# Decoder layer: rescheduling of Pool constant setup, the residual load and scratch-row zeroing across the two attention pipelines

A Trainium2 kernel in raw Bass, reviewed for correctness before it was run.

## The reference

~~~python
import numpy as np
import jax
import jax.numpy as jnp
def _softmax(x, axis=-1):
    return jax.nn.softmax(x, axis=axis)
def _gelu(x):
    return jax.nn.gelu(x, approximate=True)
def _silu(x):
    return jax.nn.silu(x)
def _sigmoid(x):
    return jax.nn.sigmoid(x)
def _layernorm(x, axis=-1, eps=1e-05):
    m = jnp.mean(x, axis=axis, keepdims=True)
    v = jnp.var(x, axis=axis, keepdims=True)
    return (x - m) / jnp.sqrt(v + eps)
def _scatter_add(tgt, idx, src, axis=0):
    return tgt.at[idx].add(src)
def _segment_sum(src, seg, n):
    return jax.ops.segment_sum(src, seg, n)
kernel_name = 'mk_decoder_postln_d1_seqx_r8_be0e35'
def setup_inputs(seed: int=0):
    np.random.seed(seed)
    _w = jnp.asarray
    def _rec_inputs():
        import jax
        import jax.numpy as jnp
        _rk = jax.random.key(seed)
        x = -0.0002928 + 1 * jax.random.normal(jax.random.fold_in(_rk, 1), (16, 256, 128), jnp.float32)
        _lenS = 256 - jax.random.randint(jax.random.fold_in(_rk, 7), (16,), 0, max(1, 256 // 4) + 1, jnp.int32)
        _lenS2 = 64 - jax.random.randint(jax.random.fold_in(_rk, 8), (16,), 0, max(1, 64 // 4) + 1, jnp.int32)
        _ctx_512P = jax.random.normal(jax.random.fold_in(_rk, 11), (16, 16, 64), jnp.float32)
        _ctx_512c = jax.random.dirichlet(jax.random.fold_in(_rk, 511), 0.3 * jnp.ones((16,), jnp.float32), (16, 64))
        _ctx_512t = jnp.einsum('bsk,bkd->bsd', _ctx_512c, _ctx_512P)
        _ctx_512t = _ctx_512t * jax.lax.rsqrt(jnp.mean(jnp.square(_ctx_512t)) + 1e-12) * 0.953939
        ctx_512 = 0.00222621 + 0.99962 * (_ctx_512t + 0.3 * jax.random.normal(jax.random.fold_in(_rk, 611), (16, 64, 64), jnp.float32))
        return (x, ctx_512)
    x, ctx_512 = _rec_inputs()
    def _L0_attn_setup():
        import jax, jax.numpy as jnp
        import numpy as np
        EMB = 128
        HEADS = 16
        HEAD_DIM = EMB // HEADS
        B, S = (2, 256)
        key = jax.random.key(seed)
        k1, k2, k3 = jax.random.split(key, 3)
        scale = 0.02
        return {'x': jax.random.normal(k1, (B, S, EMB), dtype=jnp.float32), 'W_qkv': jax.random.normal(k2, (3 * EMB, EMB), dtype=jnp.float32) * scale, 'b_qkv': jnp.zeros((3 * EMB,), dtype=jnp.float32), 'W_out': jax.random.normal(k3, (EMB, EMB), dtype=jnp.float32) * scale, 'b_out': jnp.zeros((EMB,), dtype=jnp.float32)}
    _L0_attn_all = _L0_attn_setup()
    _L0_attn_in = {k: v for k, v in _L0_attn_all.items() if k in ('W_qkv', 'b_qkv', 'W_out', 'b_out')}
    del _L0_attn_all
    def _L0_xattn_setup():
        import jax, jax.numpy as jnp
        import numpy as np
        B, T, TC, C, CC, H = (2, 256, 64, 128, 64, 16)
        D = C // H
        def _heads(t):
            b, l, _ = t.shape
            return t.reshape(b, l, H, D).transpose(0, 2, 1, 3)
        key = jax.random.key(seed)
        ks = jax.random.split(key, 18)
        w = lambda k, i, o: jax.random.normal(k, (i, o), jnp.float32) / np.sqrt(i).astype(np.float32)
        return {'x': jax.random.normal(ks[0], (B, T, C), jnp.float32), 'cross_input': jax.random.normal(ks[1], (B, TC, CC), jnp.float32), 'Wk': w(ks[2], C, C), 'bk': jnp.zeros((C,), jnp.float32), 'Wq': w(ks[3], C, C), 'bq': jnp.zeros((C,), jnp.float32), 'Wv': w(ks[4], C, C), 'bv': jnp.zeros((C,), jnp.float32), 'Wck': w(ks[5], CC, C), 'bck': jnp.zeros((C,), jnp.float32), 'Wcq': w(ks[6], C, C), 'bcq': jnp.zeros((C,), jnp.float32), 'Wcv': w(ks[7], CC, C), 'bcv': jnp.zeros((C,), jnp.float32), 'Wp': w(ks[8], C, C), 'bp': jnp.zeros((C,), jnp.float32)}
    _L0_xattn_all = _L0_xattn_setup()
    _L0_xattn_in = {k: v for k, v in _L0_xattn_all.items() if k in ('Wk', 'bk', 'Wq', 'bq', 'Wv', 'bv', 'Wck', 'bck', 'Wcq', 'bcq', 'Wcv', 'bcv', 'Wp', 'bp')}
    del _L0_xattn_all
    def _L0_ffn_setup():
        import jax, jax.numpy as jnp
        import numpy as np
        TOP_K = 2
        key = jax.random.key(seed)
        k1, k2, k3, k4 = jax.random.split(key, 4)
        B, S, H, F, E = (2, 256, 128, 352, 8)
        hidden_states = jax.random.normal(k1, (B, S, H), dtype=jnp.float32)
        wqkv = jax.random.normal(k2, (3 * E, H), dtype=jnp.float32) * 0.02
        w1 = jax.random.normal(k3, (E, 2 * F, H), dtype=jnp.float32) * 0.02
        w2 = jax.random.normal(k4, (E, H, F), dtype=jnp.float32) * 0.02
        return {'hidden_states': hidden_states, 'wqkv': wqkv, 'w1': w1, 'w2': w2}
    _L0_ffn_all = _L0_ffn_setup()
    _L0_ffn_in = {k: v for k, v in _L0_ffn_all.items() if k in ('wqkv', 'w1', 'w2')}
    del _L0_ffn_all
    return {'x': x, 'ctx_512': ctx_512, 'L0_attn_W_qkv': _L0_attn_in['W_qkv'], 'L0_attn_b_qkv': _L0_attn_in['b_qkv'], 'L0_attn_W_out': _L0_attn_in['W_out'], 'L0_attn_b_out': _L0_attn_in['b_out'], 'L0_xattn_Wk': _L0_xattn_in['Wk'], 'L0_xattn_bk': _L0_xattn_in['bk'], 'L0_xattn_Wq': _L0_xattn_in['Wq'], 'L0_xattn_bq': _L0_xattn_in['bq'], 'L0_xattn_Wv': _L0_xattn_in['Wv'], 'L0_xattn_bv': _L0_xattn_in['bv'], 'L0_xattn_Wck': _L0_xattn_in['Wck'], 'L0_xattn_bck': _L0_xattn_in['bck'], 'L0_xattn_Wcq': _L0_xattn_in['Wcq'], 'L0_xattn_bcq': _L0_xattn_in['bcq'], 'L0_xattn_Wcv': _L0_xattn_in['Wcv'], 'L0_xattn_bcv': _L0_xattn_in['bcv'], 'L0_xattn_Wp': _L0_xattn_in['Wp'], 'L0_xattn_bp': _L0_xattn_in['bp'], 'L0_ffn_wqkv': _L0_ffn_in['wqkv'], 'L0_ffn_w1': _L0_ffn_in['w1'], 'L0_ffn_w2': _L0_ffn_in['w2']}
def reference(x, ctx_512, L0_attn_W_qkv, L0_attn_b_qkv, L0_attn_W_out, L0_attn_b_out, L0_xattn_Wk, L0_xattn_bk, L0_xattn_Wq, L0_xattn_bq, L0_xattn_Wv, L0_xattn_bv, L0_xattn_Wck, L0_xattn_bck, L0_xattn_Wcq, L0_xattn_bcq, L0_xattn_Wcv, L0_xattn_bcv, L0_xattn_Wp, L0_xattn_bp, L0_ffn_wqkv, L0_ffn_w1, L0_ffn_w2):
    import jax
    import jax.numpy as jnp
    def _L0_attn_ref(x, W_qkv, b_qkv, W_out, b_out):
        import jax, jax.numpy as jnp
        import numpy as np
        EMB = 128
        HEADS = 16
        HEAD_DIM = EMB // HEADS
        B, S = (2, 256)
        b = x.shape[0]
        qkv = jnp.einsum('bse,fe->bsf', x, W_qkv) + b_qkv
        qkv = qkv.reshape(b, HEADS, -1, 3 * HEAD_DIM)
        q, k, v = jnp.split(qkv, 3, axis=-1)
        score = jnp.einsum('bhqd,bhkd->bhqk', q, k) / np.sqrt(HEAD_DIM).astype(np.float32)
        weights = jax.nn.softmax(score, axis=-1)
        context = jnp.einsum('bhqk,bhkd->bhqd', weights, v)
        context = jnp.transpose(context, (0, 2, 1, 3)).reshape(b, -1, EMB)
        out = jnp.einsum('bse,fe->bsf', context, W_out) + b_out
        return out
    def _L0_xattn_ref(x, cross_input, Wk, bk, Wq, bq, Wv, bv, Wck, bck, Wcq, bcq, Wcv, bcv, Wp, bp):
        import jax, jax.numpy as jnp
        import numpy as np
        B, T, TC, C, CC, H = (2, 256, 64, 128, 64, 16)
        D = C // H
        def _heads(t):
            b, l, _ = t.shape
            return t.reshape(b, l, H, D).transpose(0, 2, 1, 3)
        scale = np.float32(1.0 / np.sqrt(D))
        q = _heads(x @ Wq + bq)
        k = _heads(x @ Wk + bk)
        v = _heads(x @ Wv + bv)
        att = jnp.einsum('bhqd,bhkd->bhqk', q, k) * scale
        causal = jnp.tril(jnp.ones((T, T), bool))
        att = jnp.where(causal[None, None], att, -jnp.inf)
        y = jnp.einsum('bhqk,bhkd->bhqd', jax.nn.softmax(att, axis=-1), v)
        qc = _heads(x @ Wcq + bcq)
        kc = _heads(cross_input @ Wck + bck)
        vc = _heads(cross_input @ Wcv + bcv)
        attc = jnp.einsum('bhqd,bhkd->bhqk', qc, kc) * scale
        y = y + jnp.einsum('bhqk,bhkd->bhqd', jax.nn.softmax(attc, axis=-1), vc)
        y = y.transpose(0, 2, 1, 3).reshape(x.shape[0], T, C)
        return y @ Wp + bp
    def _L0_ffn_ref(hidden_states, wqkv, w1, w2):
        import jax, jax.numpy as jnp
        import numpy as np
        TOP_K = 2
        b, s, h = hidden_states.shape
        E = w1.shape[0]
        mixed = hidden_states @ wqkv.T
        q, k, v = jnp.split(mixed, 3, axis=-1)
        q = q.astype(jnp.float32)
        k = k.astype(jnp.float32)
        v = v.astype(jnp.float32)
        attn = jax.nn.softmax(q[..., :, None] * k[..., None, :], axis=-1)
        logits = jnp.einsum('bsej,bsj->bse', attn, v).reshape(-1, E)
        top_logits, idx = jax.lax.top_k(logits, TOP_K)
        scores = jax.nn.softmax(top_logits.astype(jnp.float32), axis=-1).astype(hidden_states.dtype)
        N = b * s
        x = hidden_states.reshape(N, h)
        token_ids = jnp.repeat(jnp.arange(N), TOP_K)
        expert_ids = idx.reshape(-1)
        x_rep = x[token_ids]
        out = jnp.zeros_like(x_rep)
        for e in range(E):
            h1 = x_rep @ w1[e].T
            a, g = jnp.split(h1, 2, axis=-1)
            he = jax.nn.silu(a) * g @ w2[e].T
            out = out + jnp.where((expert_ids == e)[:, None], he, jnp.zeros((), out.dtype))
        out = out * scores.reshape(-1, 1)
        combined = out.reshape(N, TOP_K, h).sum(axis=1)
        return combined.reshape(b, s, h)
    x = _layernorm(x + _L0_attn_ref(x, L0_attn_W_qkv, L0_attn_b_qkv, L0_attn_W_out, L0_attn_b_out), axis=-1)
    x = _layernorm(x + _L0_xattn_ref(x, ctx_512, L0_xattn_Wk, L0_xattn_bk, L0_xattn_Wq, L0_xattn_bq, L0_xattn_Wv, L0_xattn_bv, L0_xattn_Wck, L0_xattn_bck, L0_xattn_Wcq, L0_xattn_bcq, L0_xattn_Wcv, L0_xattn_bcv, L0_xattn_Wp, L0_xattn_bp), axis=-1)
    x = _layernorm(x + _L0_ffn_ref(x, L0_ffn_wqkv, L0_ffn_w1, L0_ffn_w2), axis=-1)
    return x
_drawn_inputs = setup_inputs
def setup_inputs(seed=0):
    import zlib
    import numpy as np
    out = dict(_drawn_inputs(seed))
    spreads = {'L0_attn_b_qkv': (0.0, 0.8),
     'L0_attn_b_out': (0.0, 0.1),
     'L0_xattn_bk': (0.0, 0.8),
     'L0_xattn_bq': (0.0, 0.476),
     'L0_xattn_bv': (0.0, 0.1),
     'L0_xattn_bck': (0.0, 0.8),
     'L0_xattn_bcq': (0.0, 0.378),
     'L0_xattn_bcv': (0.0, 0.1),
     'L0_xattn_bp': (0.0, 0.1)}
    factors = {'L0_attn_W_qkv': 8.0,
     'L0_attn_W_out': 8.0,
     'L0_ffn_wqkv': 8.0,
     'L0_ffn_w1': 8.0,
     'L0_ffn_w2': 8.0}
    for name, (base, spread) in spreads.items():
        noise = np.random.default_rng([zlib.crc32(name.encode()), seed]).standard_normal(out[name].shape)
        drawn = base * np.exp(spread * noise) if base else spread * noise
        out[name] = jnp.asarray(drawn.astype(out[name].dtype))
    for name, factor in factors.items():
        out[name] = (out[name] * factor).astype(out[name].dtype)
    return out
~~~

## The kernel before

This version passed the check below.

Parts that the change does not touch are left out, as marked.

~~~python
from contextlib import ExitStack
import numpy as np
import concourse.bass as bass
from concourse import mybir
F32, BF16, I32, U32 = mybir.dt.float32, mybir.dt.bfloat16, mybir.dt.int32, mybir.dt.uint32
ALU = mybir.AluOpType
ACT = mybir.ActivationFunctionType
AX = mybir.AxisListType
def decoder_layer(nc, x, ctx_in, aW, ab, aWo, abo, W, rwqkv, w1, w2, out):
    B, T, C = x.shape
    H, D = 16, C // 16
    NT = T // 128
    SCALE = float(1.0 / np.sqrt(np.float32(D)))
    EPS = 1e-5
    KS, MROW = 96, 96
    NBUF = 3
    es = ExitStack()
    with es:
        def sb(name, shape, dt=F32):
            return es.enter_context(nc.sbuf_tensor(name, shape, dt))
        def sem(name):
            return es.enter_context(nc.semaphore(name))
        X = sb("X", [128, B * NT, C])
# ... lines 24 to 33 left out
        WTA = part(arena1, 512)
# ... lines 35 to 41 left out
        M = part(arena1, NT * H).rearrange("p (a b) -> p a b", b=H)
# ... lines 43 to 52 left out
        P = [arenaP[:, 4 * T * i:4 * T * (i + 1)].rearrange("p (a b c) -> p a b c", a=2, b=2) for i in range(5)]
        TK = ctx_in.shape[1]
        CK = ctx_in.shape[2]
# ... lines 56 to 89 left out
        FF = F2 // 2
        KF = (128, 128, FF - 256)
        NC = 8
        WAVES = (18, 14)
        TOP = 2
        G4 = 4
        BLOCKS = [-(-(TOP * n + E_ - 1) // G4) * G4 for n in WAVES]
        NTT = B * NT
        NBK = sum(BLOCKS)
# ... lines 99 to 101 left out
        NW = max(WAVES)
        NK = NTT // 2
        NCH = 24
# ... lines 105 to 113 left out
        A = part(arena1, NW * 64).rearrange("p (t a b) -> p t a b", a=8, b=8)
        G = part(arena1, NW * 32, BF16).rearrange("p (t a b) -> p t a b", a=8, b=8)
        EQ = part(arena1, NW * 32, BF16).rearrange("p (t a b) -> p t a b", a=8, b=8)
# ... lines 117 to 130 left out
        ZEROS = [(w, lo, min(lo + 16, BLOCKS[w])) for w in range(2) for lo in range(0, BLOCKS[w], 16)]
        wrr = sb("wrr", [24, C])
        wrT = sb("wrT", [C, 24])
        LT = sb("LT", [128, 8, 8])
# ... lines 135 to 164 left out
        xs = [nc.dram_tensor(f"xs{w}", (128 * BLOCKS[w], C), F32, kind="Internal").ap() for w in range(2)]
        ys = [nc.dram_tensor(f"ys{w}", (128 * BLOCKS[w], C), F32, kind="Internal").ap() for w in range(2)]
        scr_qkc = nc.dram_tensor("scr_qkc", (9, 128, T), BF16, kind="Internal").ap()
        scr_kc = nc.dram_tensor("scr_kc", (3, B, 128, TK), BF16, kind="Internal").ap()
        scr_vc = nc.dram_tensor("scr_vc", (B * TK, C), F32, kind="Internal").ap()
# ... lines 170 to 179 left out
        scr_qk = nc.dram_tensor("scr_qk", (6, 128, T), BF16, kind="Internal").ap()
        scr_v = nc.dram_tensor("scr_v", (16, T, D), F32, kind="Internal").ap()
        PS = es.enter_context(nc.psum_tensor("PS", [128, 8 * 512], F32))
# ... lines 183 to 185 left out
        AUX = PS[:, 512 * 7:512 * 8]
        BK = [PS[:, 512 * i:512 * i + 512] for i in range(8)]
# ... lines 188 to 284 left out
        f_const = sem("f_const")
        f_zero = sem("f_zero")
        r_chain = sem("r_chain")
        r_exp = sem("r_exp")
# ... lines 289 to 356 left out
        S_SLOTS = {4: ("SA", 0, 2), 5: ("SA", 2, 4), 6: ("SA", 4, 6), 7: ("SA", 6, 8),
# ... lines 358 to 360 left out
        LAG = dict(ranges)
        UNITS = ([((17, 5 + e // 2), "w2", e, 0) for e in range(8)]
                 + [((18, i), "w1", (6, 7, 0, 1)[i // 2], i % 2) for i in range(8)]
                 + [((19, i), "w1", 2 + i // 2, i % 2) for i in range(8)])
        ROUTE = ((14, 0), (14, 1), (14, 3), (14, 4), (14, 6), (14, 7), (14, 8), (14, 9), (15, 0), (15, 2), (15, 5))
# ... lines 366 to 370 left out
        def _(pe):
# ... lines 372 to 377 left out
            WV = WTA[:, 0:384].rearrange("p (j x) -> p j x", x=24)[:, :, 16:24]
# ... lines 379 to 697 left out
            pe.wait_ge(c_ot_sb, 2 * B)
            pe.wait_ge(f_w_sb, len(UNITS))
            pe.wait_ge(c_p_sb, 10 * B)
            pe.wait_ge(mx_sb, B - 1)
# ... lines 702 to 877 left out
        def _(dve):
            dve.memset(zrow[:], 0.0).then_inc(f_zero, 1)
            dve.wait_ge(wTA_ps, 1)
            dve.tensor_copy(WTA[:], AUX).then_inc(wTA_sb, 1)
# ... lines 882 to 884 left out
            ONES = float(np.frombuffer(bytes((0x80, 0x3F)) * 2, np.float32)[0])
# ... lines 886 to 1211 left out
                if k >= 2:
                    dve.wait_ge(g_out[k % 2], 16 * (k // 2))
                for t in range(2):
                    dve.tensor_scalar(yo[k % 2][:, t, :], acc[k % 2][:, t, :], mv4[k % 2][:, t, 0:1], rs4[k % 2][:, t:t + 1],
                                      ALU.subtract, ALU.mult).then_inc(g_yo, 1)
            def copy_xT(g, p):
                dve.wait_ge(b_xT_ps, count(g + 1))
                dve.wait_ge(b_h_ps, count(g * 4 - 4))
                dve.tensor_copy(xbT[p][:].rearrange("p a b -> p (a b)"), BK[7]).then_inc(b_xT_sb, 1)
            def copy_y(j, u, h, p):
                dve.wait_ge(b_y_ps, count(j + 1))
                if u == 0:
                    dve.wait_ge(b_y_out[p], count(h * 16))
                dve.tensor_copy(ysb[p][:, u, :], BK[6][:, 0:128]).then_inc(b_y_sb, 1)
            def step(g, h, p, more=True):
                for u in range(4):
                    j = g * 4 + u
                    dve.wait_ge(b_sa, count(j + 1))
                    dve.wait_ge(b_heT_ps, count(j - 1))
                    dve.tensor_tensor(he[u % 2][:], sa[u % 2][:], BK[2 + u % 2][:, 0:FF], ALU.mult).then_inc(b_he, 1)
                    if u >= 2:
                        copy_y(j - 2, u - 2, h, p)
                    elif not (isinstance(j, int) and j < 2):
                        copy_y(j - 2, u + 2, h, 1 - p)
                    if u == 1 and more:
                        copy_xT(g + 1, 1 - p)
                    if isinstance(g, int) and (g, u) == (0, 2):
                        dve.wait_ge(rxT_ps, B)
                        dve.wait_ge(mx_ps, B - 1)
                        dve.tensor_copy(rxT, AUX[:, 256:512]).then_inc(rxT_sb, 1)
                    if isinstance(g, int) and g < 4:
                        for piece in ROUTE1.get((g, u), ()):
                            route(1, piece)
                        if (g, u) == (3, 3):
                            place_rows(1)
                    if isinstance(g, int) and g >= NG - 5:
                        k = 2 * (g - (NG - 5)) + u // 2
                        if u % 2 == 0 and k < WAVES[0] // 2:
                            combine(k)
                        if u % 2 == 1 and 0 < k <= WAVES[0] // 2:
                            finish(k - 1)
            copy_xT(0, 0)
            for g in range(4):
                step(g, g // 2, g % 2)
            span(dve, 4, NG - 5, step)
            for g in range(NG - 5, NG - 1):
                step(g, g // 2, g % 2)
            step(NG - 1, NG // 2 - 1, 1, more=False)
            copy_y(NBK - 2, 2, 0, 1)
            copy_y(NBK - 1, 3, 0, 1)
            for k in range(WAVES[0] // 2, NK):
                combine(k)
                if k > WAVES[0] // 2:
                    finish(k - 1)
            finish(NK - 1)
        @block.gpsimd
        def _(pool):
            pool.memset(ident[:], 0.0).then_inc(ident_ok, 1)
            pool.wait_ge(ident_ok, 1)
            pool.affine_select(out=ident[:], in_=ident[:], compare_op=ALU.not_equal, fill=1.0, base=0, pattern=[[-1, 128]],
                               channel_multiplier=1).then_inc(ident_ok, 1)
            def clear(k):
                pool.memset(Qs[k][0:96, :].bitcast(F32), 0.0).then_inc(zero_ok[k], 1)
                pool.memset(Vp[k][:], 0.0).then_inc(vp_ok[k], 1)
                pool.wait_ge(vp_ok[k], 1)
                v = Vp[k][:].rearrange("p t (m g) x -> p (t m) g x", g=2)
                for g in range(2):
                    pool.memset(v[:, :, g, 16 + g:17 + g], 1.0).then_inc(vp_ok[k], 1)
            def clear_cross():
                for k in range(NBUF):
                    pool.memset(Qcs[k][0:96, :].bitcast(F32), 0.0).then_inc(zeroc_ok, 1)
                    pool.memset(Kcs[k][0:96, :], 0.0).then_inc(zeroc_ok, 1)
                    pool.memset(VCp[k][:], 0.0).then_inc(vcp_ok, 1)
            def masks():
                pool.wait_ge(ident_ok, 2)
                pool.memset(maskq[:], 0.0).then_inc(mask_ok, 1)
                pool.memset(maskk[:], 0.0).then_inc(mask_ok, 1)
                pool.wait_ge(mask_ok, 2)
                for m, sign in ((maskq, 1), (maskk, -1)):
                    pool.affine_select(out=m[:], in_=m[:], compare_op=ALU.is_ge, fill=-1e38, base=0, pattern=[[-sign, 128]],
                                       channel_multiplier=sign).then_inc(mask_ok, 1)
                pool.tensor_copy(identb[:], ident[:]).then_inc(mask_ok, 1)
                pool.memset(half[:], -0.5).then_inc(mask_ok, 1)
            def constants():
                pool.memset(onesb[:], 1.0).then_inc(f_const, 1)
                pool.memset(trib[:], 1.0).then_inc(f_const, 1)
                pool.memset(LT[:], 1.0).then_inc(f_const, 1)
                pool.iota(iota_i[:], [[1, 64]], base=0, channel_multiplier=0).then_inc(f_const, 1)
                pool.wait_ge(f_const, 4)
                pool.affine_select(out=trib[:], in_=trib[:], compare_op=ALU.is_ge, fill=0.0, base=-1, pattern=[[1, 128]],
                                   channel_multiplier=-1).then_inc(f_const, 1)
                pool.affine_select(out=LT[:], in_=LT[:], compare_op=ALU.is_ge, fill=0.0, base=-1, pattern=[[1, 8], [-1, 8]],
                                   channel_multiplier=0).then_inc(f_const, 1)
                pool.tensor_copy(iota[:], iota_i[:]).then_inc(f_const, 1)
                pool.wait_ge(f_const, 7)
                pool.tensor_scalar(iota128[:], iota[:, 0:32], 128.0, None, ALU.mult).then_inc(f_const, 1)
            clear(0)
            pool.wait_ge(cA_in, 64)
            def step(t, u, on):
                if "E" in on:
                    b = t - 4
                    pool.wait_ge(r_sb, count(b))
                    pool.tensor_tensor(xb[:], X[:, bass.ds(b * 2, 2), :] if not isinstance(b, int) else X[:, 2 * b:2 * b + 2, :],
                                       boA[:].unsqueeze(1).to_broadcast((128, 2, C)), ALU.add).then_inc(xb_sb, 1)
                if "P" in on:
                    pool.wait_ge(qk_sb, count(t * 2 + 2))
                    pool.wait_ge(parts_out, count(t * 16))
                    settle(pool)
                    pool.tensor_copy(parts[:, 0:6:3, :], qk32[:]).then_inc(split, 1)
                    pool.wait_ge(split, count(t * 4 + 1))
                    pool.tensor_tensor(res[:], qk32[:], parts[:, 0:6:3, :], ALU.subtract).then_inc(split, 1)
                    pool.wait_ge(split, count(t * 4 + 2))
                    settle(pool)
                    pool.tensor_copy(parts[:, 1:6:3, :], res[:]).then_inc(split, 1)
                    pool.wait_ge(split, count(t * 4 + 3))
                    pool.tensor_tensor(parts[:, 2:6:3, :], res[:], parts[:, 1:6:3, :], ALU.subtract).then_inc(split, 1)
                if "E" in on:
                    b = t - 4
                    pool.wait_ge(mv_sb, count(b * 2 + 2))
                    pool.wait_ge(rstd_sb, count(b))
                    settle(pool)
                    pool.tensor_scalar(ve[:], mv[:, :, 1], EPS, None, ALU.add).then_inc(ve_sb, 1)
                    pool.wait_ge(ve_sb, count(b + 1))
                    pool.wait_ge(x1_sb, count(b * 2))
                    pool.tensor_tensor(rstd[:], ve[:], half[:], ALU.pow).then_inc(rstd_sb, 1)
                if isinstance(t, int) and t in (1, 2):
                    clear(t)
                if isinstance(t, int) and t == 3:
                    clear_cross()
                    masks()
                if isinstance(t, int) and t == 4:
                    constants()
                if isinstance(t, int) and t == 3:
                    for i in range(4):
                        pool.wait_ge(x_in[i], 16)
            SENT0 = {(15, 1): (0, 5), (16, 0): (5, 9), (16, 1): (9, 16), (17, 0): (16, 21), (17, 1): (21, 26), (18, 0): (26, 31), (18, 1): (31, 36)}
            def send(w, lo, hi):
                for n in range(lo, hi):
                    t, k = T0[w] + n // TOP, n % TOP
                    pool.indirect_dma_start(xs[w], bass.IndirectOffsetOnAxis(ap=slot_u[:, k, t:t + 1], axis=0), X[:, t, :], None).then_inc(x_sent[w], 16)
            def step2(t, u, on):
                if "P" in on:
                    pool.wait_ge(x1_sb, count(t * 2 + 2)) if isinstance(t, int) else None
                    pool.wait_ge(c_xT_ps, count(t))
                    settle(pool)
                    src = X[:, 2 * t:2 * t + 2, :] if isinstance(t, int) else X[:, bass.ds(t * 2, 2), :]
                    pool.tensor_copy(x2in[:], src).then_inc(c_x2in, 1)
                if "E" in on:
                    b = t - 4
                    pool.wait_ge(c_r_sb, count(b))
                    pool.tensor_tensor(xb[:], X[:, bass.ds(b * 2, 2), :] if not isinstance(b, int) else X[:, 2 * b:2 * b + 2, :],
                                       bpx[:].unsqueeze(1).to_broadcast((128, 2, C)), ALU.add).then_inc(c_xb_sb, 1)
                if "L" in on:
                    b = t - 1
                    pool.wait_ge(c_v_sb, count(b + 1))
                    pool.wait_ge(c_pv_ps, count(b * 6 - 12))
                    settle(pool)
                    vd = Vp[(u - 1) % 3][:].rearrange("p t (m g) x -> p (t m) g x", g=2)
                    vs = vsb[:].rearrange("p t (m g d) -> p (t m) g d", g=2, d=D)
                    for g in range(2):
                        pool.tensor_copy(vd[:, :, g, 8 * g:8 * g + 8], vs[:, :, g, :]).then_inc(c_vp_sb, 1)
                if "P" in on:
                    p3 = parts3[:].rearrange("p (g a) t -> p g a t", a=3)
                    pool.wait_ge(c_qk_sb, count(t * 2 + 2))
                    pool.wait_ge(c_qc_sb, count(t + 1))
                    pool.wait_ge(c_parts_out, count(t * 16))
                    settle(pool)
                    pool.tensor_copy(p3[:, :, 0, :], qkc32[:]).then_inc(c_split, 1)
                    pool.wait_ge(c_split, count(t * 4 + 1))
                    pool.tensor_tensor(res3[:], qkc32[:], p3[:, :, 0, :], ALU.subtract).then_inc(c_split, 1)
                    pool.wait_ge(c_split, count(t * 4 + 2))
                    settle(pool)
                    pool.tensor_copy(p3[:, :, 1, :], res3[:]).then_inc(c_split, 1)
                    pool.wait_ge(c_split, count(t * 4 + 3))
                    pool.tensor_tensor(p3[:, :, 2, :], res3[:], p3[:, :, 1, :], ALU.subtract).then_inc(c_split, 1)
                if isinstance(t, int) and (t, 0) in SENT0:
                    send(0, *SENT0[t, 0])
                if "E" in on:
                    b = t - 4
                    pool.wait_ge(c_mv_sb, count(b * 2 + 2))
                    pool.wait_ge(c_rstd_sb, count(b))
                    settle(pool)
                    pool.tensor_scalar(ve[:], mv[:, :, 1], EPS, None, ALU.add).then_inc(c_ve_sb, 1)
                    pool.wait_ge(c_ve_sb, count(b + 1))
                    pool.wait_ge(x2_sb, count(b * 2))
                    pool.tensor_tensor(rstd[:], ve[:], half[:], ALU.pow).then_inc(c_rstd_sb, 1)
                if isinstance(t, int) and (t, 1) in SENT0:
                    if t == 15:
                        pool.wait_ge(r_slots, 1)
                        pool.wait_ge(zeroed, 16 * len(ZEROS))
                    send(0, *SENT0[t, 1])
            def between(t):
                if t == 0:
                    pool.wait_ge(cx_in, 144)
                if 1 <= t <= 3:
                    pool.wait_ge(pv_ps, 4 * (B - 3 + t))
                if t == 3:
                    pool.wait_ge(x1_sb, 2 * B)
            run(pool, step, step2, between)
            pool.wait_ge(r_slots, 2)
            send(1, 0, TOP * WAVES[1])
            def norm(k):
                pool.wait_ge(g_mv, 2 * k + 2)
                if k:
                    pool.wait_ge(g_rs, k)
                pool.tensor_scalar(ve4[:], mv4[k % 2][:, :, 1], EPS, None, ALU.add).then_inc(g_ve, 1)
                pool.wait_ge(g_ve, k + 1)
                if k >= 2:
                    pool.wait_ge(g_yo, 2 * k - 2)
                pool.tensor_tensor(rs4[k % 2][:], ve4[:], half[:], ALU.pow).then_inc(g_rs, 1)
            def gather(k):
                w = int(2 * k >= T0[1])
                last = GW0 if w == 0 else NG
                pool.wait_ge(b_y_out[0], 16 * ((last + 1) // 2))
                pool.wait_ge(b_y_out[1], 16 * (last // 2))
                if k >= 8:
                    pool.wait_ge(g_acc, 2 * (k - 8) + 2)
                for t in range(2):
                    for r_ in range(TOP):
                        pool.indirect_dma_start(gat[k][:, r_, t, :], None, ys[w],
                                                bass.IndirectOffsetOnAxis(ap=slot_u[:, r_, 2 * k + t:2 * k + t + 1], axis=0)).then_inc(g_in[k % 8], 16)
            NK0 = WAVES[0] // 2
            for k in range(NK0):
                gather(k)
            for k in range(NK0):
                norm(k)
            for k in range(NK0, NK):
                gather(k)
                if k >= NK0 + 2:
                    norm(k - 2)
            norm(NK - 2)
            norm(NK - 1)
        @block.sync
        def _(sp):
            xv = x.rearrange("b (c p) f -> p (b c) f", p=128)
            sp.dma_start(WnatA[:, 0:3, :], aW.rearrange("(c p) e -> p c e", p=128)).then_inc(wA_in, 16)
            sp.dma_start(WnatA[:, 3, :], aWo).then_inc(wA_in, 16)
            bx = ab.rearrange("(j x) -> x j", x=24)
            for a in range(2):
                sp.dma_start(bqkA[:, a:a + 1], bx[8 * a:8 * a + 8, :], allow_slow_non_contiguous=True).then_inc(cA_in, 16)
            sp.dma_start(bvA[:].rearrange("p (j d) -> p j d", d=8), ab.rearrange("(j x) -> j x", x=24)[:, 16:24].unsqueeze(0).to_broadcast((128, 16, 8))).then_inc(cA_in, 16)
            sp.dma_start(boA[:], abo.unsqueeze(0).to_broadcast((128, C))).then_inc(cA_in, 16)
            rows1 = scr_qk.rearrange("a (d j) t -> (a d) (j t)", d=8)
            def clear_rows(lo, hi):
                for w, b0, b1 in ZEROS[lo:hi]:
                    sp.dma_start(xs[w].rearrange("(b p) f -> p b f", p=128)[:, b0:b1, :],
                                 zrow[:].unsqueeze(1).to_broadcast((128, b1 - b0, C))).then_inc(zeroed, 16)
            def step(t, u, on):
                if "P" in on:
                    sp.wait_ge(xT_ps, count(t - 2))
                    settle(sp)
                    sp.wait_ge(xin_in, count(t * 16))
                    settle(sp)
                    settle(sp)
                    sp.dma_start(xin[u][:], (x[t] if isinstance(t, int) else x[bass.ds(t, 1)].rearrange("o n f -> (o n) f")).rearrange("(c p) f -> p c f", p=128)).then_inc(xin_in, 16)
                if isinstance(t, int) and t == 0:
                    for n, name in enumerate(("Wq", "Wk", "Wcq", "Wv", "Wp")):
                        sp.dma_start(Wx[:, n, :], W[name]).then_inc(wx_in, 16)
                    sp.dma_start(cin, ctx_in.rearrange("(n u) t c -> (u t) n c", u=2)).then_inc(cin_in, 16)
                    sp.dma_start(Wckr[:, 0, :], W["Wck"]).then_inc(cx_in, 16)
                    sp.dma_start(Wckr[:, 1, :], W["Wcv"]).then_inc(cx_in, 16)
                    for n, name in enumerate(("bq", "bk", "bcq", "bck")):
                        sp.dma_start(bx3[:, n:n + 1], W[name].rearrange("(h d) -> d h", d=D), allow_slow_non_contiguous=True).then_inc(cx_in, 16)
                    for tile, name in ((bvx, "bv"), (bcvx, "bcv"), (bpx, "bp")):
                        sp.dma_start(tile[:], W[name].unsqueeze(0).to_broadcast((128, C))).then_inc(cx_in, 16)
                    sp.dma_start(wrr[:], rwqkv).then_inc(f_wr_in, 16)
                if "L" in on:
                    b = t - 1
                    k = (u - 1) % 3
                    sp.wait_ge(parts_out, count(b * 16 + 16))
                    settle(sp)
                    sp.wait_ge(v_out, count(b * 32 + 32))
                    settle(sp)
                    sp.wait_ge(stacks_in, count(b * 96))
                    settle(sp)
                    sp.wait_ge(v_in, count(b * 64))
                    settle(sp)
                    sp.wait_ge(st_ps, count(b * 8 - 16))
                    settle(sp)
                    if isinstance(b, int) and b < NBUF:
                        sp.wait_ge(zero_ok[k], 4)
                    for n, o in ((3, 0), (2, 24), (1, 40)):
                        sp.dma_start(Qs[k][o:o + 8 * n, :], rows1[0:8 * n, :]).then_inc(stacks_in, 16)
                        a = (3 - n) * 8 + 24
                        sp.dma_start(Ks[k][o:o + 8 * n, :], rows1[a:a + 8, :].unsqueeze(0).to_broadcast((n, 8, H * T))).then_inc(stacks_in, 16)
                    sp.wait_ge(pv_ps, count(b * 4 - 8))
                    settle(sp)
                    if isinstance(b, int) and b < NBUF:
                        sp.wait_ge(vp_ok[k], 3)
                    vr = scr_v.rearrange("(kt j) (i m g) d -> kt g (j i) m d", kt=2, i=16, g=2)
                    for kt in range(2):
                        for g in range(2):
                            dst = Vp[k][:, kt, :, :].rearrange("p (m g) x -> p m g x", g=2)[:, :, g, 8 * g:8 * g + 8]
                            sp.dma_start(dst, vr[kt, g]).then_inc(v_in, 16)
                if "P" in on:
                    sp.wait_ge(v_sb, count(t + 1))
                    settle(sp)
                    sp.wait_ge(v_in, count(t * 64))
                    settle(sp)
                    for c in range(2):
                        sp.dma_start(scr_v[:, 128 * c:128 * c + 128, :].rearrange("j p d -> p j d"),
                                     vsb[:, c, :].rearrange("p (j d) -> p j d", d=8)).then_inc(v_out, 16)
                if "SB" in on:
                    b = t - 2
                    k = (u - 2) % 3
                    sp.wait_ge(mb_sb, count(b * 2 + 2))
                    settle(sp)
                    sp.wait_ge(m_in, count(b * 64))
                    settle(sp)
                    for c in range(2):
                        for f in range(2):
                            sp.dma_start(Qs[k][MROW + c:MROW + c + 1, 2048 * f:2048 * f + 2048].rearrange("o (q h) -> o q h", h=H),
                                         Mb[:, c, 16 * f:16 * f + 16]).then_inc(m_in, 16)
                if "P" in on:
                    sp.wait_ge(split, count(t * 4 + 4))
                    settle(sp)
                    sp.wait_ge(stacks_in, count(t * 96))
                    settle(sp)
                    sp.dma_start(scr_qk.rearrange("a p t -> p a t"), parts[:]).then_inc(parts_out, 16)
                if isinstance(t, int) and t == 2:
                    for i in range(4):
                        n = B * NT // 4
                        sp.dma_start(X[:, n * i:n * i + n, :], xv[:, n * i:n * i + n, :]).then_inc(x_in[i], 16)
                if isinstance(t, int) and t == 3:
                    sp.wait_ge(kc_split, 5)
                    for a in range(3):
                        sp.dma_start(scr_kc[a].rearrange("b p t -> p b t"), kcp[:, a, :].rearrange("p (b t) -> p b t", t=TK)).then_inc(kc_out, 16)
                    sp.wait_ge(vc_sb, 1)
                    sp.dma_start(scr_vc.rearrange("(n p) c -> p n c", p=128), vc32.rearrange("p (n c) -> p n c", c=C)).then_inc(vc_out, 16)
                if isinstance(t, int) and t in (3, 4):
                    sp.wait_ge(f_zero, 1)
                    clear_rows(t - 3, t - 2)
            rows2 = scr_qkc.rearrange("a (d h) t -> (a d) (h t)", d=D)
            def step2(t, u, on):
                if "L" in on:
                    b = t - 1
                    k = (u - 1) % 3
                    sp.wait_ge(c_parts_out, count(b * 16 + 16))
                    settle(sp)
                    sp.wait_ge(c_stacks_in, count(b * 224))
                    settle(sp)
                    sp.wait_ge(c_st_ps, count(b * 10 - 20))
                    settle(sp)
                    for n, o in ((3, 0), (2, 24), (1, 40)):
                        sp.dma_start(Qs[k][o:o + 8 * n, :], rows2[0:8 * n, :]).then_inc(c_stacks_in, 16)
                        sp.dma_start(Qcs[k][o:o + 8 * n, :], rows2[48:48 + 8 * n, :]).then_inc(c_stacks_in, 16)
                        a = (3 - n) * 8 + 24
                        sp.dma_start(Ks[k][o:o + 8 * n, :], rows2[a:a + 8, :].unsqueeze(0).to_broadcast((n, 8, H * T))).then_inc(c_stacks_in, 16)
                        kb = (scr_kc[3 - n][b] if isinstance(b, int) else scr_kc[3 - n][bass.ds(b, 1)].rearrange("o p t -> (o p) t")).rearrange("(d h) t -> d (h t)", d=D)
                        sp.dma_start(Kcs[k][o:o + 8 * n, :], kb.unsqueeze(0).to_broadcast((n, 8, H * TK))).then_inc(c_stacks_in, 16)
                    sp.wait_ge(c_pv_ps, count(b * 6 - 12))
                    settle(sp)
                    vb = scr_vc[bass.ds(b * TK, TK)] if not isinstance(b, int) else scr_vc[b * TK:b * TK + TK]
                    vb = vb.rearrange("t (m g d) -> g t m d", g=2, d=D)
                    for g in range(2):
                        sp.dma_start(VCp[k][64 * g:64 * g + 64, :, 8 * g:8 * g + 8], vb[g]).then_inc(c_stacks_in, 16)
                if "SB" in on:
                    b = t - 2
                    k = (u - 2) % 3
                    sp.wait_ge(c_mT_sb, count(b * 2 + 2))
                    settle(sp)
                    sp.wait_ge(c_m_in, count(b * 64))
                    settle(sp)
                    for c in range(2):
                        for stack, o in ((Qs, 0), (Qcs, 2 * H)):
                            sp.dma_start(stack[k][MROW + c:MROW + c + 1, :].rearrange("o (r q) -> o r q", q=128),
                                         mT[o:o + 2 * H, c, :]).then_inc(c_m_in, 16)
                if "P" in on:
                    sp.wait_ge(c_split, count(t * 4 + 4))
                    settle(sp)
                    sp.wait_ge(c_stacks_in, count(t * 224))
                    settle(sp)
                    sp.dma_start(scr_qkc.rearrange("a p t -> p a t"), parts3[:]).then_inc(c_parts_out, 16)
                if isinstance(t, int) and t in (3, 4, 14):
                    clear_rows(*{3: (2, 3), 4: (3, 4), 14: (4, 6)}[t])
                if isinstance(t, int) and t in (17, 18):
                    sp.wait_ge(c_st_ps, 10 * (B - 2) if t == 17 else 10 * (B - 1))
                    for n, e0, ne in (((1, 6, 2), (2, 0, 2)) if t == 17 else ((3, 2, 2), (4, 4, 2))):
                        st_, o = W1R[e0]
                        sp.dma_start(f32(st_[:])[0:W1ROWS, o:o + 1024 * ne].rearrange("p (e x) -> p e x", e=ne),
                                     w1[e0:e0 + ne].rearrange("e (p k) c -> p e (k c)", k=8)).then_inc(f_w1_in[n - 1], 16)
            def between(t):
                if t == 1:
                    sp.wait_ge(zeroc_ok, 3 * NBUF)
                    sp.wait_ge(vcp_ok, 3 * NBUF)
                    sp.wait_ge(kc_out, 48)
                    sp.wait_ge(vc_out, 16)
                if 1 <= t <= 3:
                    sp.wait_ge(st_ps, 8 * (B - 3 + t))
                    sp.wait_ge(pv_ps, 4 * (B - 3 + t))
                if t == 4:
                    for i in range(2):
                        sp.dma_start(w2r[:, 4 * i:4 * i + 4, :], w2[4 * i:4 * i + 4].rearrange("e c f -> c e f")).then_inc(f_w2_in, 16)
            run(sp, step, step2, between)
            def rows(t, g):
                a = t.rearrange("(g b p) f -> g p b f", b=4, p=128)
                return a[g] if isinstance(g, int) else a[bass.ds(g, 1)].rearrange("o p b f -> (o p) b f")
            def load(g, p, w):
                sp.wait_ge(b_xT_ps, count(g - 1)) if not isinstance(g, int) or g >= 2 else None
                settle(sp)
                sp.dma_start(xblk[p][:], rows(xs[w], g - w * GW0)).then_inc(b_x_in[p], 16)
            def store(g, p, w):
                sp.wait_ge(b_y_sb, count(g * 4 + 4))
                settle(sp)
                sp.dma_start(rows(ys[w], g - w * GW0), ysb[p][:]).then_inc(b_y_out[p], 16)
            sp.wait_ge(x_sent[0], 16 * TOP * WAVES[0])
            sp.wait_ge(c_pv_ps, 6 * B)
            load(0, 0, 0)
            load(1, 1, 0)
            def deliver(k):
                sp.wait_ge(g_yo, 2 * k + 2)
                sp.dma_start(out[k].rearrange("(c p) f -> p c f", p=128), yo[k % 2]).then_inc(g_out[k % 2], 16)
            def step(lw, sw):
                def _(g, h, p):
                    if lw is not None:
                        load(g + 2, p, lw)
                    if isinstance(g, int) and g >= NG - 5:
                        for k in (2 * (g - (NG - 5)) - 1, 2 * (g - (NG - 5))):
                            if 0 <= k < WAVES[0] // 2:
                                deliver(k)
                    store(g, p, sw)
                return _
            span(sp, 0, GW0 - 2, step(0, 0))
            sp.wait_ge(x_sent[1], 16 * TOP * WAVES[1])
            span(sp, GW0 - 2, GW0, step(1, 0))
            span(sp, GW0, NG - 5, step(1, 1))
            for g in range(NG - 5, NG):
                step(1 if g < NG - 2 else None, 1)(g, g // 2, g % 2)
            for k in range(WAVES[0] // 2, NK):
                deliver(k)
            for o in g_out:
                sp.wait_ge(o, 16 * (NK // 2))
def kernel(**inputs):
    import concourse.bacc as bacc
    from concourse.bass_utils import run_bass_kernel_spmd
    nc = bacc.Bacc("TRN2", target_bir_lowering=False, num_devices=1)
    arrays, a = {}, {}
    for name, value in inputs.items():
        arrays[name] = np.ascontiguousarray(value)
        a[name] = nc.dram_tensor(name, arrays[name].shape, mybir.dt.from_np(arrays[name].dtype), kind="ExternalInput").ap()
    out = nc.dram_tensor("out", arrays["x"].shape, F32, kind="ExternalOutput").ap()
    cross = {k.removeprefix("L0_xattn_"): v for k, v in a.items() if k.startswith("L0_xattn_")}
    decoder_layer(nc, a["x"], a["ctx_512"], a["L0_attn_W_qkv"], a["L0_attn_b_qkv"], a["L0_attn_W_out"], a["L0_attn_b_out"],
                  cross, a["L0_ffn_wqkv"], a["L0_ffn_w1"], a["L0_ffn_w2"], out)
    return run_bass_kernel_spmd(nc, [arrays], core_ids=[0]).results[0]["out"]
~~~

## The change

The change spreads one-time work away from the crowded first trips of the self-attention pipeline. Pool builds the causal masks and small constants one trip later and the routing constants near the end of phase one. The residual tensor `X` is loaded one trip earlier. All six zero-fills of the expert scratch rows now run in the cross-attention pipeline, one per trip from trip 4, with the rest at `B - 2`. The arithmetic is meant to stay the same.

~~~diff
--- before.py
+++ after.py
@@ -1337,10 +1337,11 @@
                 if isinstance(t, int) and t in (1, 2):
                     clear(t)
                 if isinstance(t, int) and t == 3:
                     clear_cross()
+                if isinstance(t, int) and t == 4:
                     masks()
-                if isinstance(t, int) and t == 4:
+                if isinstance(t, int) and t == B - 2:
                     constants()
                 if isinstance(t, int) and t == 3:
                     for i in range(4):
                         pool.wait_ge(x_in[i], 16)
@@ -1527,9 +1528,9 @@
                     settle(sp)
                     sp.wait_ge(stacks_in, count(t * 96))
                     settle(sp)
                     sp.dma_start(scr_qk.rearrange("a p t -> p a t"), parts[:]).then_inc(parts_out, 16)
-                if isinstance(t, int) and t == 2:
+                if isinstance(t, int) and t == 1:
                     for i in range(4):
                         n = B * NT // 4
                         sp.dma_start(X[:, n * i:n * i + n, :], xv[:, n * i:n * i + n, :]).then_inc(x_in[i], 16)
                 if isinstance(t, int) and t == 3:
@@ -1537,11 +1538,8 @@
                     for a in range(3):
                         sp.dma_start(scr_kc[a].rearrange("b p t -> p b t"), kcp[:, a, :].rearrange("p (b t) -> p b t", t=TK)).then_inc(kc_out, 16)
                     sp.wait_ge(vc_sb, 1)
                     sp.dma_start(scr_vc.rearrange("(n p) c -> p n c", p=128), vc32.rearrange("p (n c) -> p n c", c=C)).then_inc(vc_out, 16)
-                if isinstance(t, int) and t in (3, 4):
-                    sp.wait_ge(f_zero, 1)
-                    clear_rows(t - 3, t - 2)
             rows2 = scr_qkc.rearrange("a (d h) t -> (a d) (h t)", d=D)
             def step2(t, u, on):
                 if "L" in on:
                     b = t - 1
@@ -1581,10 +1579,13 @@
                     settle(sp)
                     sp.wait_ge(c_stacks_in, count(t * 224))
                     settle(sp)
                     sp.dma_start(scr_qkc.rearrange("a p t -> p a t"), parts3[:]).then_inc(c_parts_out, 16)
-                if isinstance(t, int) and t in (3, 4, 14):
-                    clear_rows(*{3: (2, 3), 4: (3, 4), 14: (4, 6)}[t])
+                if isinstance(t, int) and 4 <= t < 8:
+                    sp.wait_ge(f_zero, 1)
+                    clear_rows(t - 4, t - 3)
+                if isinstance(t, int) and t == B - 2:
+                    clear_rows(4, len(ZEROS))
                 if isinstance(t, int) and t in (17, 18):
                     sp.wait_ge(c_st_ps, 10 * (B - 2) if t == 17 else 10 * (B - 1))
                     for n, e0, ne in (((1, 6, 2), (2, 0, 2)) if t == 17 else ((3, 2, 2), (4, 4, 2))):
                         st_, o = W1R[e0]
~~~

## The check

The check is the build for the chip, then a run in the instruction-level simulator with its race detector on. The run must end, and the outputs must be finite and agree with the reference within bounds. The ways it can end:

A. it passes
B. a data race: two accesses to the same memory (SBUF, PSUM or DRAM) that nothing orders, a PSUM bank conflict among them
C. a semaphore race: a wait that different increments can meet, or an increment or clear that is not ordered with a wait and can change what the wait sees
D. deadlock or hang: instructions wait on each other for ever, whether the build finds the cycle, the simulator stops, or the run times out
E. NaN or inf turns up in an output or on the way
F. wrong values: finite, but they differ from the reference by more than the check allows
G. a read of memory that was never written or still holds another tile's data, or an access out of bounds
H. the build refuses the kernel: no space, an operand or instruction that the hardware rules do not allow, or a check of the builder such as low-precision accumulation
I. the chip stops the program with an error

## The review, before the run

**Pool, `half` (highest risk).** In the code shown, `half` has one writer: `pool.memset(half[:], -0.5).then_inc(mask_ok, 1)`, the last line of `masks()`. In phase one its reader is also Pool: `pool.tensor_tensor(rstd[:], ve[:], half[:], ALU.pow)`, under `if "E" in on:` with `b = t - 4`.

Batch 0 has b = 0, so its E work can only run at t = 4. The order inside Pool `step` is the E add into `xb`, the P split, the E `ve` and `rstd` pair, then `clear(t)`, `clear_cross()` and `masks()`.

- Before: `masks()` ran at the end of trip 3, so `half` held -0.5 when trip 4 raised `ve` to it.
- After: `masks()` runs at the end of trip 4, after the `pow` of the same trip.

The first `pow` therefore reads memory that nothing has written. Its waits (`ve_sb` ≥ 1, `x1_sb` ≥ 0, and earlier `mv_sb` ≥ 2) do not involve `mask_ok`. None could save it, because the write comes later in the same instruction stream.

The spelling `half[:]` suggests its own SBUF tensor rather than an arena part, so the simulator holds NaN there. A variance raised to NaN gives NaN in `rstd`. That scales both row tiles of batch 0, which go into `X` and on to cross-attention, routing and the output. From b = 1 onward `half` is correct. The mask fill of -1e38 instead of -inf suggests the run is held to finite values throughout.

**Other products of `masks()`.** `maskq`, `maskk` and `identb` appear to serve only the causal attention of phase two, and one trip later is early enough for that. If an engine needed `mask_ok` ≥ 6 before producing `mv_sb` for batch 0, trip 4 would deadlock. Self-attention is not causal, so this is unlikely.

**`constants()` at t = `B - 2` = 14.** It needs t to be a Python int at 14 in phase one. `ROUTE` begins at (14, 0) and the old `clear_rows` used 14, so phase two unrolls 14. Both phases go through the same `run`, so phase one probably does too. The visible users of these constants belong to routing, well after phase-one trip 14.

**Zero-fill counts.** `BLOCKS` is 44 and 36, so `ZEROS` has 3 + 3 = 6 entries and Pool waits for `16 * len(ZEROS)` = 96. The new calls cover 0..3 at trips 4..7 and 4..5 at trip 14, so the count is right if trips 5, 6 and 7 are ints.

This is the second doubtful place. Buffers rotate modulo 3; trip 4 is known to be an int before, and trip 14 after. A loop unrolled by three therefore covers 5..13, 8..13 or 11..13. If it starts at 5, entries 1..3 are never issued, `zeroed` stops at 48, and Pool hangs at `(15, 1)`. That hang would come long after the `pow` of phase-one trip 4.

**`zrow`.** `f_zero` is waited on before each of the first four fills. Later fills on the same queue follow those waits. Safe.

**`xs` ordering.** The scatter still waits for all of `zeroed`, and later loads wait for `x_sent`. Safe.

**`X` load at t = 1.** `x_in[i]` is still waited on by Pool at t = 3, before the first read of `X` at t = 4. Nothing visible uses `X` as scratch earlier. Safe apart from hidden aliases.

**Semaphore totals.** `mask_ok` still reaches 6, `f_const` 8, `f_zero` 1 and each `x_in[i]` 16. Moving the code changes no increment.

**Shapes, space, PSUM.** No operand, tensor or bank changes, so the build has nothing new to refuse.

**Least trust:** `masks()` at t = 4, below the `pow` that uses `half`. The cause is a read before initialisation. In plain SBUF it shows as NaN, so E is preferred to G.

Chances: A 3, B 4, C 1, D 13, E 55, F 1, G 21, H 1, I 1.

Forecast: E.

## The result

The version read memory that it had not written, or went out of bounds.

~~~text
RuntimeError: Attempt to read data for sbuf tensor half (id: 8) accessed memory that's uninitialized
~~~

## The repair

A later version passed the same check. Against the failing version:

~~~diff
--- before.py
+++ after.py
@@ -1330,22 +1330,22 @@
                     pool.wait_ge(mv_sb, count(b * 2 + 2))
                     pool.wait_ge(rstd_sb, count(b))
                     settle(pool)
                     pool.tensor_scalar(ve[:], mv[:, :, 1], EPS, None, ALU.add).then_inc(ve_sb, 1)
                     pool.wait_ge(ve_sb, count(b + 1))
                     pool.wait_ge(x1_sb, count(b * 2))
                     pool.tensor_tensor(rstd[:], ve[:], half[:], ALU.pow).then_inc(rstd_sb, 1)
                 if isinstance(t, int) and t in (1, 2):
                     clear(t)
+                if isinstance(t, int) and t == 2:
+                    masks()
                 if isinstance(t, int) and t == 3:
                     clear_cross()
-                if isinstance(t, int) and t == 4:
-                    masks()
                 if isinstance(t, int) and t == B - 2:
                     constants()
                 if isinstance(t, int) and t == 3:
                     for i in range(4):
                         pool.wait_ge(x_in[i], 16)
             SENT0 = {(15, 1): (0, 5), (16, 0): (5, 9), (16, 1): (9, 16), (17, 0): (16, 21), (17, 1): (21, 26), (18, 0): (26, 31), (18, 1): (31, 36)}
             def send(w, lo, hi):
                 for n in range(lo, hi):
                     t, k = T0[w] + n // TOP, n % TOP
~~~

## Why

**The fault.** The change moves `masks()` on Pool from trip 3 to trip 4. Besides building the masks, `masks()` fills the exponent tensor with `pool.memset(half[:], -0.5).then_inc(mask_ok, 1)`. In the lines printed, nothing else writes `half`.

Phase one reads it in Pool `step`, under `if "E" in on:`, with `pool.tensor_tensor(rstd[:], ve[:], half[:], ALU.pow)`. The batch there is `b = t - 4`, so batch 0 is handled in trip 4.

In code order, trip 4 of Pool `step` then runs as follows:

1. The E block adds into `xb`.
2. The P block splits `qk32`, if P is active in that trip.
3. The second E block writes `ve`, waits on `ve_sb` and `x1_sb`, and raises `ve` to the power `half`.
4. `if isinstance(t, int) and t == 4:` calls `masks()`, which writes `half`.

Step 3 reads what step 4 has yet to write, and both are in one engine's stream. No wait could save it, since the writer stands behind the reader. The simulator stops at the read: `Attempt to read data for sbuf tensor half (id: 8) accessed memory that's uninitialized`. It reports the access itself, before a result can carry NaN to an output.

Two neighbouring versions bracket the trip. With `masks()` at the end of trip 3 the check passed. With it at the end of trip 4 the read failed. That agrees with a first read of `half` in trip 4.

**The repair.** Two edits do it. The block `if isinstance(t, int) and t == 4:` / `masks()` goes, and `if isinstance(t, int) and t == 2:` / `masks()` appears after `clear(t)`. Pool now fills `half` two trips before the first `pow` reads it. The wait at the head of `masks()`, `pool.wait_ge(ident_ok, 2)`, is met by the two `ident` instructions at the start of Pool's program, so the earlier place adds no new dependency on another engine.

This cures the fault and does not merely quiet the check: `rstd` of batch 0 again gets the intended exponent. Trip 3, as in the passing version, would also precede the read. The repair took trip 2, and nothing shown says that trip 2 was needed for correctness.

**Lines that have nothing to do with it.** The repair leaves the rest of the change in place:

- `constants()` at `t == B - 2`.
- The `X` load at `t == 1`.
- The zero-fills at `4 <= t < 8` and at `t == B - 2` in `step2`.

The repaired version passed with all of these. That also settles the doubt over trips 5, 6 and 7. Pool waits for `16 * len(ZEROS)` = 96 on `zeroed`, so a skipped fill would have left that wait unmet.

**Not settled.** The message names the tensor but neither the instruction nor the engine. That the reader is the `pow` of trip 4 follows from the code and the bracket. The lines of `run`, the declaration of `half` and any use of it in omitted lines cannot be seen.

## On a chip

Yes, it would do harm: the first `pow` would take whatever bytes `half` held as its exponent, so `rstd` of batch 0, and the rows it scales, would be wrong unless those bytes happened to be -0.5 from earlier. This rests on the order of the code. Nothing shown says what SBUF holds at the start of a run or that the chip would report the read.

## The review in hindsight

The review named the cause but chose another letter. It found that "The first `pow` therefore reads memory that nothing has written", naming the tensor, the trip and the order of the two instructions. The deciding step was to list the only visible writer of `half`, then count `b = t - 4` to place the first reader in trip 4, above the moved call.

The step that went wrong was the last one: "In plain SBUF it shows as NaN, so E is preferred to G." It assumed that the simulator would let the NaN fill flow into `rstd` and report a bad value later. The question was what fails first, and the read comes before any result computed from it. Having written "The cause is a read before initialisation", the review had reason to put the read ahead of its consequence.

The hang it weighed over trips 5, 6 and 7 was a fair suspicion that the printed lines could not close. The repaired version, which kept those fills, closed it by passing.

## What to carry to other kernels

When a setup helper moves to a later loop trip, list every tensor it writes, not only those its name suggests, and find the first trip in which each is read. Compare positions within the trip as well: on one in-order engine, if the tensor's sole writer is placed after the reader, the first read finds no data, and no semaphore helps. Under this simulator an unwritten SBUF tensor can be reported at the read itself, before any NaN reaches an output.
